# A change to a kernel

A Trainium2 kernel in raw Bass for eight cores. Each change is traced through the code before it is run; then its result is given, and at the end why.

## The inputs

From the reference program:

~~~python
kernel_name = 'mk_sandwich_d2_jaxref_1024_82a218'
~~~

The reference program's inputs, by name, type and shape, before any split over the cores:

~~~text
L0_attn_x: float32 [16, 2048, 1024]
L0_attn_ln1_w: float32 [1024]
L0_attn_ln1_b: float32 [1024]
L0_attn_ln2_w: float32 [1024]
L0_attn_ln2_b: float32 [1024]
L0_attn_time_decay: float32 [1024]
L0_attn_time_first: float32 [1024]
L0_attn_time_mix_k: float32 [1, 1, 1024]
L0_attn_time_mix_v: float32 [1, 1, 1024]
L0_attn_time_mix_r: float32 [1, 1, 1024]
L0_attn_w_key: float32 [1024, 1024]
L0_attn_w_value: float32 [1024, 1024]
L0_attn_w_recept: float32 [1024, 1024]
L0_attn_w_output: float32 [1024, 1024]
L0_attn_f_time_mix_k: float32 [1, 1, 1024]
L0_attn_f_time_mix_r: float32 [1, 1, 1024]
L0_attn_f_w_key: float32 [1024, 4096]
L0_attn_f_w_recept: float32 [1024, 1024]
L0_attn_f_w_value: float32 [4096, 1024]
L0_ffn_W_r: float32 [1024, 1024]
L0_ffn_W_k: float32 [1024, 1024]
L0_ffn_W_v: float32 [1024, 1024]
L0_ffn_mu_r: float32 [1024]
L0_ffn_mu_k: float32 [1024]
L1_attn_w_qkv: float32 [1024, 3072]
L1_attn_w_out: float32 [1024, 1024]
L1_ffn_W_r: float32 [1024, 1024]
L1_ffn_W_k: float32 [1024, 1024]
L1_ffn_W_v: float32 [1024, 1024]
L1_ffn_mu_r: float32 [1024]
L1_ffn_mu_k: float32 [1024]
~~~

## The kernel

This version passes the check below. Parts that the changes do not touch are left out, as marked.

~~~python
import contextlib
import numpy as np
import concourse.bass as bass
import concourse.mybir as mybir
F32 = mybir.dt.float32
BF16 = mybir.dt.bfloat16
AF = mybir.ActivationFunctionType
ALU = mybir.AluOpType
D = 1024
EPS = 1e-5
class Signal:
    def __init__(self, nc, stack, name):
        self.h = stack.enter_context(nc.semaphore(name))
        self.n = 0
        self.b = 0
    def up(self, by=1):
        self.n += by
        return self.h
class Tables:
    def __init__(self):
        self.now = None
# ... lines 22 to 25 left out
class Signals:
    NAMES = (
        "ident",
        "w_ld0", "w_ld1", "w_ld2", "w_ld3", "w_cast", "prm",
        "x_ld0", "x_ld1", "c_ld0", "c_ld1", "r_ld",
        "st0", "st1", "st2", "st3",
        "bn", "var", "std", "lnr", "ybf", "tp", "yt", "aff",
        "dif", "mix", "k_ps", "k_ev", "v_ps", "v_ev", "r_ps", "r_ev",
# ... lines 34 to 40 stand in the diff
        self.every = [Signal(nc, stack, n) for n in self.NAMES]
        for n, s in zip(self.NAMES, self.every):
            self.__setattr__(n, s)
# ... lines 44 to 50 left out
def ln_vector(v, S, xs, st, ag, ve, nb, k):
    nt = len(xs)
    for i, x in enumerate(xs):
        v.bn_stats(st[:, 12 * i:12 * i + 6], x[:, 0:512]).then_inc(S.bn.up(), 1)
        v.bn_stats(st[:, 12 * i + 6:12 * i + 12], x[:, 512:1024]).then_inc(S.bn.up(), 1)
    v.wait_ge(S.bn.h, S.bn.n)
    for i in range(nt):
        v.bn_aggr(ag[:, 2 * i:2 * i + 2], st[:, 12 * i:12 * i + 12]).then_inc(S.bn.up(), 1)
    v.wait_ge(S.bn.h, S.bn.n)
    v.tensor_scalar(ve, ag[:, 1:2 * nt:2], EPS, None, ALU.add).then_inc(S.var.up(), 1)
    v.wait_ge(S.std.h, S.std.b + k + 1)
    v.reciprocal(ve, ve).then_inc(S.bn.up(), 1)
    v.wait_ge(S.bn.h, S.bn.n)
    v.scalar_tensor_tensor(nb, ag[:, 0:2 * nt:2], -1.0, ve, ALU.mult, ALU.mult).then_inc(S.lnr.up(), 1)
def ln_root(a, S, ve, k):
    S.tables.use(a, "sqrt_and_others")
    a.wait_ge(S.var.h, S.var.b + k + 1)
    a.activation(ve, ve, AF.Sqrt).then_inc(S.std.up(), 1)
    a.wait_ge(S.lnr.h, S.lnr.b + k + 1)
def rows(ap):
    return ap.rearrange("(r p) c -> r p c", p=128)
def stats_rows(v, S, x, st, i):
    v.bn_stats(st[:, 12 * i:12 * i + 6], x[0]).then_inc(S.bn.up(), 1)
    v.bn_stats(st[:, 12 * i + 6:12 * i + 12], x[1]).then_inc(S.bn.up(), 1)
def stats_end(v, S, st, ag, nm, nt):
    v.wait_ge(S.bn.h, S.bn.n)
    for i in range(nt):
        v.bn_aggr(ag[:, 2 * i:2 * i + 2], st[:, 12 * i:12 * i + 12]).then_inc(S.bn.up(), 1)
    v.wait_ge(S.bn.h, S.bn.n)
    v.tensor_scalar(nm, ag[:, 0:2 * nt:2], -1.0, None, ALU.mult).then_inc(S.var.up(), 1)
def stats_vector(v, S, xs, st, ag, nm, k):
    nt = len(xs)
    if k >= 2:
        v.wait_ge(S.std.h, S.std.b + (2 + nt) * (k - 1))
    for i, x in enumerate(xs):
        stats_rows(v, S, x, st, i)
    stats_end(v, S, st, ag, nm, nt)
def stats_scalar(a, S, ag, nm, ve, nb, eps, nt, k):
    S.tables.use(a, "natural_log_exp_and_others")
    a.wait_ge(S.var.h, S.var.b + k + 1)
    a.activation(ve, ag[:, 1:2 * nt:2], AF.Ln, bias=eps[:, 0:1]).then_inc(S.std.up(), 1)
    a.wait_ge(S.std.h, S.std.n)
    a.activation(ve, ve, AF.Exp, scale=-0.5).then_inc(S.std.up(), 1)
    a.wait_ge(S.std.h, S.std.n)
# ... lines 95 to 100 stand in the diff
class MixerMem:
    def __init__(self, nc):
        self.top = 0
        def at(name, shape, dt):
            size = 4 if dt == F32 else 2
            for n in shape[1:]:
                size *= n
            t = nc.alloc_sbuf_tensor_at("A" + name, shape, dt, offset=MEM0 + self.top)
            self.top += (size + 31) // 32 * 32
            return t
        self.wk, self.wv, self.wr, self.wo = [at(n, [128, 8, 1024], BF16) for n in ("wk", "wv", "wr", "wo")]
        self.xt = at("xt", [128, 4, 1024], F32)
        self.xr = at("xr", [128, 4, 1024], F32)
        self.ybf = at("ybf", [128, 4, 1024], BF16)
        self.yT = at("yT", [128, 8, 513], BF16)
        self.diff = at("diff", [128, 8, 512], BF16)
        self.mixk = at("mixk", [128, 8, 512], BF16)
        self.mixv = at("mixv", [128, 8, 512], BF16)
        self.mixr = at("mixr", [128, 2, 8, 512], BF16)
        self.ek = at("ek", [128, 3, 512], F32)
        self.d1n = at("d1n", [128, 2, 512], F32)
        self.ab = at("ab", [128, 2, 2, 513], F32)
        self.den = at("den", [128, 4, 512], F32)
        self.mp = at("mp", [128, 8, 512], F32)
        self.sr = at("sr", [128, 4, 512], BF16)
        self.mT = at("mT", [128, 8, 512], BF16)
        self.carry = at("carry", [128, 8, 2], F32)
        self.prm = at("prm", [128, 7, 8], F32)
        self.eu8 = at("eu8", [128, 8], F32)
        self.dk8 = at("dk8", [128, 8], F32)
        self.st = at("st", [128, 2, 48], F32)
        self.ag = at("ag", [128, 2, 8], F32)
        self.nm = at("nm", [128, 2, 4], F32)
        self.ve = at("ve", [128, 3, 4], F32)
        self.nb = at("nb", [128, 3, 4], F32)
        self.vs = at("vs", [128, 2, 4], F32)
        self.ns = at("ns", [128, 2, 4], F32)
        self.zero = at("zero", [128, 8], BF16)
        self.eps = at("eps", [128, 2], F32)
def stage_wkv(nc, block, S, ident, M, x_in, z_out, wk_d, wv_d, wr_d, wo_d, prm_d):
# ... lines 141 to 147 left out
    x_rows, z_rows = rows(x_in), rows(z_out)
    xld = (S.c_ld0, S.c_ld1, S.z_ld0, S.z_ld1)
    zst = (S.o_st0, S.o_st1, S.o_st2, S.o_st3)
    NS = 8
    NR = 4 * NS
    def sync(e):
        stage_entry(e, stand)
        def load(q):
            if q > 0:
                e.wait_ge(S.ybf.h, S.ybf.b + 4 * q)
            for i in range(4):
                e.dma_start(out=M.xt[:, i, :], in_=x_rows[q * 4 + i]).then_inc(S.x_ld0.up(16), 16)
# ... lines 160 to 182 left out
    def vector(v):
# ... lines 184 to 188 left out
        def stats(q):
            v.wait_ge(S.x_ld0.h, S.x_ld0.b + 64 * (q + 1))
            stats_vector(v, S, [halves(M.xt[:, i, :]) for i in range(4)], M.st[:, q % 2], M.ag[:, q % 2],
                         M.nm[:, q % 2], q)
        def mix(to, j, sig, cb):
# ... lines 194 to 271 left out
    def scalar(a):
# ... lines 273 to 278 left out
        def norm(q):
            vs, ns = M.vs[:, q % 2], M.ns[:, q % 2]
            S.tables.use(a, "natural_log_exp_and_others")
            a.wait_ge(S.var.h, S.var.b + q + 1)
            a.wait_ge(S.ybf.h, S.ybf.n)
            a.wait_ge(S.oln.h, S.oln.n)
            a.activation(vs, M.ag[:, q % 2, 1:8:2], AF.Ln, bias=M.eps[:, 1:2], scale=1.0 + EPS).then_inc(S.lnr.up(), 1)
            a.wait_ge(S.lnr.h, S.lnr.n)
            a.activation(vs, vs, AF.Exp, scale=-0.5).then_inc(S.lnr.up(), 1)
            a.wait_ge(S.lnr.h, S.lnr.n)
            for i in range(4):
                a.activation(ns[:, i:i + 1], M.nm[:, q % 2, i:i + 1], AF.Identity, scale=vs[:, i:i + 1]).then_inc(S.lnr.up(), 1)
            stats_scalar(a, S, M.ag[:, q % 2], M.nm[:, q % 2], M.ve[:, q % 3], M.nb[:, q % 3], M.eps, 4, q)
            a.wait_ge(S.lnr.h, S.lnr.n)
            if q > 0:
                a.wait_ge(S.tp.h, S.tp.b + 8 * q)
            for i in range(4):
                a.activation(M.ybf[:, i, :], M.xt[:, i, :], AF.Identity, bias=ns[:, i:i + 1],
                             scale=vs[:, i:i + 1]).then_inc(S.ybf.up(), 1)
        def turned(q):
# ... lines 299 to 305 left out
            for cb in range(8):
                a.wait_ge(S.tp.h, S.tp.b + q * 8 + cb + 1)
                a.activation(M.yT[:, cb, 1:513], pT[cb % 2][:, 0:4, :].rearrange("p a q -> p (a q)"), AF.Identity,
                             bias=M.prm[:, 1, cb:cb + 1], scale=M.prm[:, 0, cb:cb + 1]).then_inc(S.yt.up(), 1)
# ... lines 310 to 315 left out
        def y(r):
            p, i = r // 4, r % 4
            a.wait_ge(xld[r % 4].h, xld[r % 4].b + 16 * (r // 4 + 1))
            a.activation(M.xr[:, r % 4, :], M.xr[:, r % 4, :], AF.Identity, bias=M.nb[:, p % 3, i:i + 1],
                         scale=M.ve[:, p % 3, i:i + 1]).then_inc(S.oln.up(), 1)
# ... lines 321 to 467 left out
class FfnMem:
    def __init__(self, nc):
        def at(name, off, shape, dt):
            return nc.alloc_sbuf_tensor_at("F" + name, shape, dt, offset=MEM0 + off)
        self.fk = at("fk", 0, [128, 8, 4096], BF16)
        self.fr = at("fr", 65536, [128, 8, 1024], BF16)
        self.fv = at("fv", 81920, [128, 32, 1024], BF16)
        self.actb = at("actb", 139264, [128, 3, 4, 512], BF16)
        self.xt = at("xt", 151552, [128, 4, 1024], F32)
        self.yT = at("yT", 167936, [128, 8, 513], BF16)
        self.mixk = at("mixk", 176160, [128, 8, 512], BF16)
        self.ybf = at("ybf", 184352, [128, 4, 1024], BF16)
        self.diff = at("diff", 192544, [128, 2, 512], BF16)
        self.mixr = at("mixr", 194592, [128, 8, 512], BF16)
        self.srfb = at("srfb", 202784, [128, 2, 1024], BF16)
        self.st = at("st", 206880, [128, 2, 48], F32)
        self.ag = at("ag", 207264, [128, 2, 8], F32)
        self.nm = at("nm", 207328, [128, 2, 4], F32)
        self.ve = at("ve", 207360, [128, 2, 4], F32)
        self.nb = at("nb", 207392, [128, 2, 4], F32)
        self.prm = at("prm", 207424, [128, 4, 8], F32)
        self.zero = at("zero", 207552, [128, 8], BF16)
        self.eps = at("eps", 207584, [128, 1], F32)
        self.relu = at("relu", 207616, [128, 2, 512], F32)
        self.actc = at("actc", 0, [128, 2, 8, 2048], BF16)
        self.zc = at("zc", 151552, [128, 2, 4, 1024], F32)
        self.xr = at("xr", 184352, [128, 2, 1024], F32)
        self.gate = at("gate", 192544, [128, 2, 512], F32)
        self.srfc = at("srfc", 196640, [128, 4, 1024], BF16)
# ... lines 497 to 505 left out
def stage_ffn(nc, block, S, ident, M, x_in, z_in, x_out, act_d, srf_d, fk_d, fr_d, fv_d, prm_d, next_wv, next_rest):
# ... lines 507 to 512 left out
    z_rows, x_rows, o_rows = rows(z_in), rows(x_in), rows(x_out)
# ... lines 514 to 521 left out
    NS = 8
# ... lines 523 to 525 left out
    def sync(e):
        stage_entry(e, stand)
        def load(q):
            if q > 0:
                e.wait_ge(S.ybf.h, S.ybf.b + 4 * q)
            for i in range(4):
                e.dma_start(out=M.xt[:, i, :], in_=z_rows[q * 4 + i]).then_inc(S.x_ld0.up(16), 16)
# ... lines 533 to 606 left out
    def vector(v):
# ... lines 608 to 610 left out
        def norm_in(q):
            v.wait_ge(S.x_ld0.h, S.x_ld0.b + 64 * (q + 1))
            stats_vector(v, S, [halves(M.xt[:, i, :]) for i in range(4)], M.st[:, q % 2], M.ag[:, q % 2],
                         M.nm[:, q % 2], q)
# ... lines 615 to 668 left out
    def scalar(a):
        stage_entry(a, stand)
        a.wait_ge(S.step.h, S.step.b + 2)
        def root(k):
            a.wait_ge(S.ybf.h, S.ybf.n)
            a.wait_ge(S.oln.h, S.oln.n)
            ve, nb = M.ve[:, k % 2], M.nb[:, k % 2]
            stats_scalar(a, S, M.ag[:, k % 2], M.nm[:, k % 2], ve, nb, M.eps, 4, k)
            return ve, nb
        def norm_in(q, i, ve, nb):
            a.activation(M.ybf[:, i, :], M.xt[:, i, :], AF.Identity, bias=nb[:, i:i + 1],
                         scale=ve[:, i:i + 1]).then_inc(S.ybf.up(), 1)
        def turned(q):
# ... lines 682 to 686 left out
            for cb in range(8):
                a.wait_ge(S.tp.h, S.tp.b + q * 8 + cb + 1)
                a.activation(M.yT[:, cb, 1:513], pT[cb % 2][:, 0:4, :].rearrange("p a q -> p (a q)"), AF.Identity,
                             bias=M.prm[:, 1, cb:cb + 1], scale=M.prm[:, 0, cb:cb + 1]).then_inc(S.yt.up(), 1)
        ve, nb = root(0)
# ... lines 692 to 695 left out
        for q in range(NS):
            for ft in range(32):
# ... lines 698 to 702 left out
                if q + 1 < NS:
                    if ft == 15:
                        ve, nb = root(q + 1)
# ... lines 706 to 718 left out
        for u in range(NS):
            ve, nb = root(NS + u)
            for i in range(4):
                a.activation(M.zc[:, u % 2, i, :], M.zc[:, u % 2, i, :], AF.Identity, bias=nb[:, i:i + 1],
                             scale=ve[:, i:i + 1]).then_inc(S.oln.up(), 1)
# ... lines 724 to 741 left out
    def tensor(t):
        stage_entry(t, stand)
        wld = (S.p_ld7, S.p_ld8, S.p_ld9, S.p_ld10)
        def turn(q):
            for cb in range(8):
# ... lines 747 to 749 left out
                for i in range(4):
                    if cb == 0:
                        t.wait_ge(S.ybf.h, S.ybf.b + q * 4 + i + 1)
                    ins = t.transpose(pT[cb % 2][:, i, :], M.ybf[:, i, cb * 128:cb * 128 + 128], ident[:])
                ins.then_inc(S.tp.up(), 1)
        turn(0)
        for q in range(NS):
            for ft in range(32):
# ... lines 758 to 762 left out
                for ct in range(8):
                    if ft == 0:
                        t.wait_ge(S.mix.h, S.mix.b + q * 16 + ct + 1)
# ... lines 766 to 772 left out
            for g in range(8):
# ... lines 774 to 777 left out
                for ct in range(8):
                    if g == 0:
                        t.wait_ge(S.mix.h, S.mix.b + q * 16 + 8 + ct + 1)
# ... lines 781 to 800 left out
    block.sync(sync)
    block.vector(vector)
    block.scalar(scalar)
# ... lines 804 to 810 stand in the diff
        self.mixk = at("mixk", 32768, [128, 2, 8, 512], BF16)
        self.mixr = at("mixr", 49152, [128, 8, 512], BF16)
# ... lines 813 to 841 stand in the diff
    pK = [mem.enter_context(nc.psum_tensor(P + f"pK{i}", [128, 512], F32)) for i in range(3)]
    mem.close()
    wr, wk, wv = M.w
    x_rows, o_rows = rows(x_in), rows(x_out)
    xld = (S.c_ld0, S.c_ld1)
    NS = 8
# ... lines 848 to 852 left out
    def sync(e):
        stage_entry(e, stand)
        e.dma_start(out=M.mur[:], in_=mu_d[0]).then_inc(S.prm.up(16), 16)
        e.dma_start(out=M.muk[:], in_=mu_d[1]).then_inc(S.prm.up(16), 16)
        def load(q):
            if q > 0:
                e.wait_ge(S.ybf.h, S.ybf.b + 4 * q)
            for i in range(4):
                e.dma_start(out=M.xt[:, i, :], in_=x_rows[q * 4 + i]).then_inc(S.x_ld0.up(16), 16)
        def again(q, i):
            r = q * 4 + i
            if r >= 2:
                e.wait_ge(S.res.h, S.res.b + r - 1)
            e.dma_start(out=M.xr[:, i % 2, :], in_=x_rows[r]).then_inc(xld[i % 2].up(16), 16)
# ... lines 867 to 877 stand in the diff
                store(p - 1, 0)
                again(p - 1, 2)
                store(p - 1, 1)
# ... lines 881 to 883 left out
        e.wait_ge(S.st0.h, S.st0.n)
    def vector(v):
        stage_entry(v, stand)
        v.memset(M.zero[:], 0.0).then_inc(S.step.up(), 1)
        v.memset(M.eps[:], EPS).then_inc(S.step.up(), 1)
        def norm_in(q):
            k = norms.index(f"in{q}")
            v.wait_ge(S.x_ld0.h, S.x_ld0.b + 64 * (q + 1))
            stats_vector(v, S, [halves(M.xt[:, i, :]) for i in range(4)], M.st[:, k % 2], M.ag[:, k % 2],
                         M.nm[:, k % 2], k)
        def mixes(q, cb):
# ... lines 895 to 900 left out
            if i >= 2:
                v.wait_ge(S.mix.h, S.mix.b + 2 * i - 2)
            d = M.diff[:, i % 2, :]
            v.tensor_sub(d, M.yT[:, cb, 1:513], M.yT[:, cb, 0:512]).then_inc(S.dif.up(), 1)
            v.wait_ge(S.dif.h, S.dif.n)
            v.scalar_tensor_tensor(M.mixr[:, cb, :], d, M.mur[:, cb:cb + 1], M.yT[:, cb, 0:512],
# ... lines 907 to 913 stand in the diff
            mixes(0, cb)
# ... lines 915 to 920 stand in the diff
                    v.wait_ge(S.v_ps.h, S.v_ps.b + p * 8)
                ru = M.relu[:, dt % 2, :]
                v.tensor_mul(M.act[:, dt, :], ru, ru).then_inc(S.act.up(), 1)
# ... lines 924 to 926 left out
            v.wait_ge(S.std.h, S.std.b + 6 * (k - 1))
            for g in range(8):
                mt, nh = g // 2, g % 2
                v.wait_ge(S.v_ps.h, S.v_ps.b + p * 8 + g + 1)
                if g == 0:
                    v.wait_ge(S.r_ev.h, S.r_ev.b + p * 8 + 8)
                    if p > 0:
                        v.wait_ge(S.st0.h, S.st0.b + 64 * p)
                v.tensor_mul(M.outf[:, mt, nh * 512:nh * 512 + 512], M.sr[:, mt, nh * 512:nh * 512 + 512],
                             pG[(p * 16 + 8 + g) % 3][:]).then_inc(S.v_ev.up(), 1)
                if nh == 1:
# ... lines 938 to 940 left out
                    stats_rows(v, S, halves(M.outf[:, mt, :]), M.st[:, k % 2], mt)
            stats_end(v, S, M.st[:, k % 2], M.ag[:, k % 2], M.nm[:, k % 2], 4)
    def scalar(a):
        stage_entry(a, stand)
        a.wait_ge(S.step.h, S.step.b + 2)
        def root(name):
            k = norms.index(name)
            a.wait_ge(S.ybf.h, S.ybf.n)
            a.wait_ge(S.oln.h, S.oln.n)
            ve, nb = M.ve[:, k % 2], M.nb[:, k % 2]
            stats_scalar(a, S, M.ag[:, k % 2], M.nm[:, k % 2], ve, nb, M.eps, 4, k)
            return ve, nb
        def norm_in(q):
            ve, nb = root(f"in{q}")
            if q > 0:
                a.wait_ge(S.tp.h, S.tp.b + 8 * q)
            for i in range(4):
                a.activation(M.ybf[:, i, :], M.xt[:, i, :], AF.Identity, bias=nb[:, i:i + 1],
                             scale=ve[:, i:i + 1]).then_inc(S.ybf.up(), 1)
        def out(i, ve, nb):
            a.activation(M.outf[:, i, :], M.outf[:, i, :], AF.Identity, bias=nb[:, i:i + 1],
                         scale=ve[:, i:i + 1]).then_inc(S.oln.up(), 1)
        def turned(q):
            if q > 0:
                a.wait_ge(S.mix.h, S.mix.b + 16 * q)
            a.wait_ge(S.yt.h, S.yt.n)
            a.copy(M.yT[:, :, 0:1], M.zero[:].unsqueeze(2) if q % 4 == 0 else M.yT[:, :, 512:513]).then_inc(S.yt.up(), 1)
            a.wait_ge(S.yt.h, S.yt.n)
# ... lines 969 to 975 stand in the diff
            if p > 0:
                ve, nb = root(f"out{p - 1}")
            S.tables.use(a, "sigmoid_and_others")
            for g in range(8):
                mt, nh = g // 2, g % 2
                if p > 0 and g < 4:
                    out(g, ve, nb)
# ... lines 983 to 987 left out
            for dt in range(8):
                n = p * 8 + dt
                a.wait_ge(S.k_ps.h, S.k_ps.b + n + 1)
                if n >= 2:
                    a.wait_ge(S.act.h, S.act.b + n - 1)
# ... lines 993 to 998 stand in the diff
    def gpsimd(g):
        stage_entry(g, stand)
        prefetch(g)
        for r in range(4 * NS):
# ... lines 1003 to 1005 left out
            g.tensor_add(M.outf[:, i, :], M.outf[:, i, :], M.xr[:, i % 2, :]).then_inc(S.res.up(), 1)
    def tensor(t):
        stage_entry(t, stand)
        def turn(q):
            for cb in range(8):
# ... lines 1011 to 1013 left out
                for i in range(4):
                    if cb == 0:
                        t.wait_ge(S.ybf.h, S.ybf.b + q * 4 + i + 1)
                    ins = t.transpose(pT[cb % 2][:, i, :], M.ybf[:, i, cb * 128:cb * 128 + 128], ident[:])
                ins.then_inc(S.tp.up(), 1)
# ... lines 1019 to 1027 left out
        for p in range(NS):
            if p == 0:
                t.wait_ge(S.p_ld4.h, S.p_ld4.n)
            for g in range(8):
                mt, nh = g // 2, g % 2
                ps = bank(p * 16 + g)
                for ct in range(8):
                    if g == 0:
                        t.wait_ge(S.mix.h, S.mix.b + p * 16 + 2 * ct + 2)
# ... lines 1037 to 1062 left out
    block.sync(sync)
    block.vector(vector)
    block.scalar(scalar)
    block.gpsimd(gpsimd)
    block.tensor(tensor)
class AttnMem:
    def __init__(self, nc):
        def at(name, off, shape, dt):
            return nc.alloc_sbuf_tensor_at("L" + name, shape, dt, offset=MEM0 + off)
        self.kT = at("kT", 0, [128, 8, 2048], BF16)
        self.qT = at("qT", 32768, [128, 8, 2048], BF16)
        self.vres = at("vres", 65536, [128, 16, 1040], BF16)
        self.osum = at("osum", 98816, [128, 16, 1024], BF16)
        self.xt = at("xt", 98816, [128, 2, 4, 1024], F32)
        self.wqkv = at("wqkv", 131584, [128, 8, 3072], BF16)
        self.odg = at("odg", 131584, [128, 2, 2, 4, 1040], BF16)
        self.vwin = at("vwin", 131584, [128, 16, 1040], BF16)
        self.ptb = at("ptb", 164864, [128, 3, 2, 512], BF16)
        self.obuf = at("obuf", 171008, [128, 2, 2, 2, 512], BF16)
# ... lines 1082 to 1096 stand in the diff
def load_wqkv(g, S, M, wqkv_d):
    for part, sig in ((1024, S.p_ld0), (0, S.p_ld1), (2048, S.p_ld2)):
# ... lines 1099 to 1106 stand in the diff
    pQ = [mem.enter_context(nc.psum_tensor(N + f"pQ{i}", [128, 512], F32)) for i in range(6)]
    mem.close()
    x_rows = x_in.rearrange("(s i g) d -> s g i d", s=2, g=4)
    xld = (S.x_ld0, S.x_ld1)
    wld = (S.p_ld0, S.p_ld1, S.p_ld2)
    xt, ybf, yT = M.xt, M.ybf, M.yT
# ... lines 1113 to 1119 stand in the diff
                e.dma_start(out=xt[:, g % 2, i, :],
                            in_=x_rows[s, g, i * 128:i * 128 + 128, :]).then_inc(xld[g % 2].up(16), 16)
    def vector(v):
        stage_entry(v, stand)
        if s == 0:
            v.memset(M.eps[:], EPS).then_inc(S.dif.up(), 1)
            v.memset(M.vres[:, :, 64:1040:65], 3.0).then_inc(S.dif.up(), 1)
        def norm(g):
# ... lines 1128 to 1134 stand in the diff
            for dt in range(8):
                v.wait_ge(S.k_ps.h, S.k_ps.b + g * 24 + dt + 1)
                v.tensor_copy(M.kT[:, dt, g:2048:4], pQ[(g * 24 + dt) % 6][:]).then_inc(S.k_ev.up(), 1)
# ... lines 1138 to 1142 left out
    def scalar(a):
# ... lines 1144 to 1146 left out
        def norm(g):
            pr = g % 2
            a.wait_ge(S.ybf.h, S.ybf.n)
            stats_scalar(a, S, ag[:, pr], nm[:, pr], ve[:, pr], nb[:, pr], M.eps, 4, g)
            if g > 0:
                a.wait_ge(S.tp.h, S.tp.b + g * 8)
            for i in range(4):
                a.activation(ybf[:, i, :], xt[:, pr, i, :], AF.Identity, bias=nb[:, pr, i:i + 1],
                             scale=ve[:, pr, i:i + 1]).then_inc(S.ybf.up(), 1)
        def turned(g):
            for cb in range(8):
# ... lines 1158 to 1164 stand in the diff
                norm(g + 1)
            for dt in range(8):
                a.wait_ge(S.k_ps.h, S.k_ps.b + g * 24 + 8 + dt + 1)
                a.activation(M.qT[:, dt, g * 512:g * 512 + 512], pQ[(g * 24 + 8 + dt) % 6][:], AF.Identity,
                             scale=0.125).then_inc(S.r_ev.up(), 1)
            if g < 3:
                turned(g + 1)
    def tensor(t):
        stage_entry(t, stand)
        def turn(g):
            for cb in range(8):
                if g * 8 + cb >= 2:
                    t.wait_ge(S.yt.h, S.yt.b + g * 8 + cb - 1)
                for i in range(4):
                    if cb == 0:
                        t.wait_ge(S.ybf.h, S.ybf.b + g * 4 + i + 1)
                    ins = t.transpose(pT[cb % 2][:, i, :], ybf[:, i, cb * 128:cb * 128 + 128], ident[:])
                ins.then_inc(S.tp.up(), 1)
# ... lines 1183 to 1193 left out
        for g in range(4):
            pr = g % 2
            for j in range(16):
# ... lines 1197 to 1199 left out
                po = bank(g * 24 + j)
                for ct in range(8):
                    if j == 0:
                        t.wait_ge(S.yt.h, S.yt.b + g * 8 + ct + 1)
                    ins = t.matmul(po, M.wqkv[:, ct, col:col + 128], yT[:, pr, ct, :], start=(ct == 0), stop=(ct == 7))
# ... lines 1205 to 1209 left out
            for j in range(8):
                mt, nh = j // 2, j % 2
                po = bank(g * 24 + 16 + j)
                for ct in range(8):
                    ins = t.matmul(po, yT[:, pr, ct, mt * 128:mt * 128 + 128],
                                   M.wqkv[:, ct, 2048 + nh * 512:2048 + nh * 512 + 512], start=(ct == 0), stop=(ct == 7))
                ins.then_inc(S.k_ps.up(), 1)
    block.sync(sync)
# ... lines 1218 to 1224 stand in the diff
    psc = [mem.enter_context(nc.psum_tensor(N + f"psc{i}", [128, 2, 512], F32)) for i in range(2)]
    poR = [mem.enter_context(nc.psum_tensor(N + f"poR{i}", [128, 512], F32)) for i in range(2)]
    poD = [mem.enter_context(nc.psum_tensor(N + f"poD{i}", [128, 512], F32)) for i in range(2)]
# ... lines 1228 to 1230 left out
    x_rows = x_in.rearrange("(s i g) d -> s g i d", s=2, g=4)
    o_rows = x_out.rearrange("(s i g) d -> s g i d", s=2, g=4)
# ... lines 1233 to 1235 left out
    wst = (S.st0, S.st1)
    xld = (S.x_ld0, S.x_ld1, S.c_ld0, S.c_ld1)
    ost = (S.o_st0, S.o_st1, S.o_st2, S.o_st3)
# ... lines 1239 to 1243 left out
    def sync(e):
# ... lines 1245 to 1249 left out
        for m in range(16):
            w = window(m)
            e.wait_ge(S.scl.h, S.scl.b + 4 * m + 4)
            for r in range(4):
# ... lines 1254 to 1259 stand in the diff
                e.wait_ge(S.res.h, S.res.b + r - 3)
                e.dma_start(out=o_rows[s, (r - 4) // 4, i * 128:i * 128 + 128, :],
                            in_=M.att[:, i, :]).then_inc(ost[i].up(16), 16)
            e.dma_start(out=M.xo[:, i, :], in_=x_rows[s, g, i * 128:i * 128 + 128, :]).then_inc(xld[i].up(16), 16)
# ... lines 1264 to 1269 left out
    def vector(v):
        stage_entry(v, stand)
        for n in range(WU):
            w, half = n // 2, n % 2
            po = (poR, poD)[n % 2]
            v.wait_ge(S.po.h, S.po.b + n + 1)
            if n >= 2:
                v.wait_ge(S.scl.h, S.scl.n)
            for hb in range(2):
                v.reciprocal(M.rs[:, n % 2, hb * 4:hb * 4 + 4],
                             po[hb][:, 64:260:65]).then_inc(S.rden.up(), 1)
# ... lines 1281 to 1283 left out
            to = M.oL[:, w % 2, half * 512:half * 512 + 512].rearrange("p (j b c) -> p j b c", b=2, c=64)
            for hb in range(2):
                v.tensor_mul(to[:, :, hb, :], po[hb][:, 0:260].rearrange("p (j c) -> p j c", c=65)[:, :, 0:64],
                             M.rs[:, n % 2, hb * 4:hb * 4 + 4].unsqueeze(2).to_broadcast([128, 4, 64])).then_inc(S.scl.up(), 1)
        def turned(p):
            it, hp = pairs[p]
            for kind in range(2):
                v.wait_ge(S.ot.h, S.ot.b + 2 * p + kind + 1)
                to = M.odg[:, it % 2, kind, :, hp * 130:hp * 130 + 130].rearrange("p i (b c) -> p b i c", c=65)
                v.tensor_copy(to, poB[kind][:, 0:528].rearrange("p (b i c) -> p b i c", b=2, c=66)[:, :, :, 0:65]
                              ).then_inc(S.og.up(), 1)
        def scaled(it, ib):
            v.wait_ge(S.og.h, S.og.n)
            for kind in range(2):
# ... lines 1298 to 1301 left out
                v.tensor_mul(o[:, :, 0:64], o[:, :, 0:64],
                             r.unsqueeze(2).to_broadcast([128, 16, 64])).then_inc(S.scl.up(), 1)
            v.wait_ge(S.scl.h, S.scl.n)
        for p, (it, hp) in enumerate(pairs):
            v.wait_ge(S.po.h, S.po.b + WU + 16 * p + 4)
            if p > 0:
                v.wait_ge(S.ob.h, S.ob.n)
            for hb in range(2):
                v.tensor_copy(M.dsb[0:65, hb, :], poD[hb][0:65, :]).then_inc(S.po_d.up(), 1)
            v.wait_ge(S.po_d.h, S.po_d.n)
            if p >= 2:
                v.wait_ge(S.ot.h, S.ot.b + 2 * p - 2)
            v.tensor_copy(M.obuf[0:65, p % 2, 0], M.dsb[0:65]).then_inc(S.ob.up(), 1)
            if p > 0:
                if hp == 1 and it >= 2:
                    v.wait_ge(S.o3.h, S.o3.b + 8 * (it - 1))
# ... lines 1318 to 1320 left out
            for hb in range(2):
                v.wait_ge(S.po.h, S.po.b + WU + 16 * p + 16)
                v.tensor_add(M.obuf[0:65, p % 2, 1, hb], poR[hb][0:65, :], M.dsb[0:65, hb, :]).then_inc(S.ob.up(), 1)
        turned(31)
        def turned4(it):
            for cb in range(4, 8):
                v.wait_ge(S.tp.h, S.tp.b + it * 8 + cb + 1)
                v.tensor_copy(M.oT[:, it % 2, cb, :], poB[cb % 2][:, 0:512]).then_inc(S.yt.up(), 1)
        turned4(0)
        for it in range(4):
            for mt in range(4):
                r = it * 4 + mt
                if mt == 2 and it < 3:
# ... lines 1334 to 1339 stand in the diff
                v.wait_ge(S.oln.h, S.oln.b + 2 * r + 2)
                v.wait_ge(xld[mt].h, xld[mt].b + 16 * (it + 1))
                v.tensor_add(M.att[:, mt, :], M.att[:, mt, :], M.xo[:, mt, :]).then_inc(S.res.up(), 1)
    def scalar(a):
        stage_entry(a, stand)
        S.tables.use(a, "natural_log_exp_and_others")
        for n in range(NU):
            a.wait_ge(S.sc.h, S.sc.b + n + 1)
            if n >= 3:
                a.wait_ge(S.po.h, S.po.b + n - 2)
            a.activation(M.ptb[:, n % 3].rearrange("p a q -> p (a q)"),
                         psc[n % 2][:].rearrange("p a q -> p (a q)"), AF.Exp).then_inc(S.pt.up(), 1)
        def turned4(it):
            for cb in range(4):
                a.wait_ge(S.tp.h, S.tp.b + it * 8 + cb + 1)
                a.copy(M.oT[:, it % 2, cb, :], poB[cb % 2][:, 0:512]).then_inc(S.aff.up(), 1)
        turned4(0)
        for it in range(4):
            for mt in range(4):
# ... lines 1359 to 1364 stand in the diff
                if r >= 4:
                    a.wait_ge(ost[mt].h, ost[mt].b + 16 * it)
                for nh in range(2):
                    a.activation(M.att[:, mt, nh * 512:nh * 512 + 512], slots[r % 3][nh], AF.Identity,
                                 bias=M.nb[:, pr, 0:1], scale=M.ve[:, pr, 0:1]).then_inc(S.oln.up(), 1)
    def gpsimd(g):
        stage_entry(g, stand)
        for a in range(8):
            g.dma_start(out=M.wout[:, a, :], in_=wout_d[a * 128:a * 128 + 128, :]).then_inc(S.p_ld3.up(16), 16)
        for q in wst:
            g.wait_ge(q.h, q.b + 512)
        for it in range(4):
            for ib in range(4):
                o = M.osum[:, it * 4 + ib, :].rearrange("p (h c) -> p h c", c=64)
                for kind in range(2):
                    g.wait_ge(S.scl.h, S.scl.b + 2 * WU + (it * 4 + ib) * 2 + kind + 1)
                    if kind:
                        g.wait_ge(S.o3.h, S.o3.n)
                    g.tensor_add(o, o, M.odg[:, it % 2, kind, ib, :].rearrange("p (h c) -> p h c", c=65)[:, :, 0:64]
                                 ).then_inc(S.o3.up(), 1)
        g.wait_ge(S.o3.h, S.o3.n)
        prefetch(g)
    def tensor(t):
        stage_entry(t, stand)
        def scores(n):
# ... lines 1390 to 1405 left out
            ins.then_inc(S.sc.up(), 1)
        def windows(n):
            w, half = window(n // 2), n % 2
            po = (poR, poD)[n % 2]
            if n % 8 == 0:
                t.wait_ge(wld[n // 8].h, wld[n // 8].n)
            if n >= 2:
                t.wait_ge(S.scl.h, S.scl.b + 2 * (n - 1))
# ... lines 1414 to 1418 left out
            ins.then_inc(S.po.up(), 1)
        def values(n):
# ... lines 1421 to 1423 left out
            po = poD if j < 4 else poR
# ... lines 1425 to 1464 left out
        def turn4(it):
            for cb in range(8):
# ... lines 1467 to 1477 left out
                ins.then_inc(S.tp.up(), 1)
# ... lines 1479 to 1494 left out
    block.sync(sync)
    block.vector(vector)
    block.scalar(scalar)
    block.gpsimd(gpsimd)
    block.tensor(tensor)
# ... lines 1500 to 1502 left out
def build_fused():
    nc = bass.Bass("TRN2", target_bir_lowering=False)
    x_in = _ap(nc, "x_in", [4096, 1024])
# ... lines 1506 to 1514 left out
    g_w = [_ap(nc, n, [1024, 1024]) for n in ("g_wrT", "g_wkT", "g_wvT")]
    g_mu = [_ap(nc, n, [128, 8]) for n in ("g_mur", "g_muk")]
    h_w = [_ap(nc, n, [1024, 1024]) for n in ("h_wrT", "h_wkT", "h_wvT")]
    h_mu = [_ap(nc, n, [128, 8]) for n in ("h_mur", "h_muk")]
    wqkv = _ap(nc, "wqkv", [1024, 3072])
# ... lines 1520 to 1524 left out
    x1 = _ap(nc, "x1", [4096, 1024], F32, kind="Internal")
    x2 = _ap(nc, "x2", [4096, 1024], F32, kind="Internal")
    x3 = _ap(nc, "x3", [4096, 1024], F32, kind="Internal")
    stack = contextlib.ExitStack()
    S = Signals(nc, stack)
    ident = stack.enter_context(nc.sbuf_tensor("ident", [128, 128], BF16))
    with nc.Block() as block:
        @block.gpsimd
        def _(g):
            g.memset(ident[:], 0.0).then_inc(S.ident.up(), 1)
            g.wait_ge(S.ident.h, 1)
            g.affine_select(out=ident[:], in_=ident[:], compare_op=ALU.not_equal, fill=1.0, base=0,
# ... lines 1537 to 1554 stand in the diff
    return np.ascontiguousarray(np.asarray(v, np.float32).reshape(8, 128).T)
def _cc(a):
    return np.ascontiguousarray(np.asarray(a, np.float32))
def kernel(**inp):
# ... lines 1559 to 1562 left out
    shared = {
# ... lines 1564 to 1584 left out
        "wqkv": _cc(inp["L1_attn_w_qkv"]), "wout": _cc(inp["L1_attn_w_out"]),
# ... lines 1586 to 1592 left out
    res = run_bass_kernel_spmd(
        nc, [{"x_in": s, **shared} for s in shards],
# ... lines 1595 to 1598 left out
~~~

## The check

Each version is built for the chip and then run in the instruction-level simulator with its race detector on. The run must end, and the outputs must be finite and agree with the reference within bounds. A version can fail by a data race, a semaphore race, a deadlock, NaN or inf, wrong values, a read of memory that it has not written, or a refusal by the build. The simulator fills memory that was never written with NaN and refuses most reads of bytes that still belong to an earlier tile.

## Change 1, to the kernel above

~~~diff
--- before.py
+++ after.py
@@ -34,7 +34,7 @@
         "rl", "act", "omul", "oln", "res", "step",
         "scan", "den", "rden", "mt",
         "vt", "vaug", "vdil", "p_ld0", "p_ld1", "p_ld2", "p_ld3", "p_ld4", "p_ld5", "p_ld6", "p_ld7", "p_ld8", "p_ld9", "p_ld10", "p_ld11", "p_ld12", "p_ld13",
-        "z_ld0", "z_ld1", "a_ld0", "a_ld1", "o_st0", "o_st1", "o_st2", "o_st3", "po_d", "sc", "pt", "po", "ob", "ot", "og", "scl", "ol", "o3",
+        "z_ld0", "z_ld1", "a_ld0", "a_ld1", "e_ld", "e_bn", "e_var", "e_std", "e_y", "o_st0", "o_st1", "o_st2", "o_st3", "po_d", "sc", "pt", "po", "ob", "ot", "og", "scl", "ol", "o3",
     )
     def __init__(self, nc, stack):
         self.tables = Tables()
@@ -95,6 +95,28 @@
     for i in range(nt):
         a.activation(nb[:, i:i + 1], nm[:, i:i + 1], AF.Identity, scale=ve[:, i:i + 1]).then_inc(S.std.up(), 1)
     a.wait_ge(S.std.h, S.std.n)
+class Early:
+    def __init__(self, S, x_rows, xt, ybf, st, ag, nm, ve, nb):
+        self.S, self.x_rows, self.xt, self.ybf_t = S, x_rows, xt, ybf
+        self.st, self.ag, self.nm, self.ve, self.nb = st, ag, nm, ve, nb
+        self.bn, self.var, self.std, self.tables = S.e_bn, S.e_var, S.e_std, S.tables
+    def load(self, e):
+        for i in range(4):
+            e.dma_start(out=self.xt[:, i, :], in_=self.x_rows[i]).then_inc(self.S.e_ld.up(16), 16)
+    def stats(self, v):
+        v.wait_ge(self.S.e_ld.h, self.S.e_ld.n)
+        stats_vector(v, self, [halves(self.xt[:, i, :]) for i in range(4)], self.st, self.ag, self.nm, 0)
+    def norm(self, a, eps):
+        stats_scalar(a, self, self.ag, self.nm, self.ve, self.nb, eps, 4, 0)
+        for i in range(4):
+            a.activation(self.ybf_t[:, i, :], self.xt[:, i, :], AF.Identity, bias=self.nb[:, i:i + 1],
+                         scale=self.ve[:, i:i + 1]).then_inc(self.S.e_y.up(), 1)
+    def counted(self):
+        S = self.S
+        S.x_ld0.b -= 64
+        S.var.b -= 1
+        S.std.b -= 6
+        S.ybf.b -= 4
 def halves(x):
     return (x[:, 0:512], x[:, 512:1024])
 MEM0 = 16800
@@ -804,7 +826,7 @@
     block.gpsimd(gpsimd)
     block.tensor(tensor)
 class CmixMem:
-    def __init__(self, nc, P, w_at):
+    def __init__(self, nc, P, w_at, x_at):
         def at(name, off, shape, dt):
             return nc.alloc_sbuf_tensor_at(P + name, shape, dt, offset=MEM0 + off)
         self.w = [at(n, off, [128, 8, 1024], BF16) for n, off in zip(("wr", "wk", "wv"), w_at)]
@@ -813,29 +835,31 @@
         self.act = at("act", 57344, [128, 8, 512], BF16)
         self.sr = at("sr", 81920, [128, 4, 1024], F32)
         self.outf = at("outf", 98304, [128, 4, 1024], F32)
-        self.xt = at("xt", 114688, [128, 4, 1024], F32)
-        self.ybf = at("ybf", 180736, [128, 4, 1024], BF16)
-        self.yT = at("yT", 188928, [128, 8, 513], BF16)
-        self.diff = at("diff", 197152, [128, 2, 512], BF16)
-        self.xr = at("xr", 199200, [128, 2, 1024], F32)
-        self.st = at("st", 207392, [128, 2, 48], F32)
-        self.ag = at("ag", 207776, [128, 2, 8], F32)
-        self.nm = at("nm", 207840, [128, 2, 4], F32)
-        self.ve = at("ve", 207872, [128, 2, 4], F32)
-        self.nb = at("nb", 207904, [128, 2, 4], F32)
-        self.mur = at("mur", 207936, [128, 8], F32)
-        self.muk = at("muk", 207968, [128, 8], F32)
-        self.zero = at("zero", 208000, [128, 8], BF16)
-        self.eps = at("eps", 208032, [128, 1], F32)
-        self.relu = at("relu", 208064, [128, 2, 512], F32)
+        self.xt = at("xt", x_at, [128, 4, 1024], F32)
+        self.ybf = at("ybf", 197152, [128, 4, 1024], BF16)
+        self.yT = at("yT", 180736, [128, 8, 513], BF16)
+        self.diff = at("diff", 209440, [128, 2, 512], BF16)
+        self.xr = at("xr", 188960, [128, 2, 1024], F32)
+        self.st = at("st", 211488, [128, 2, 48], F32)
+        self.ag = at("ag", 211872, [128, 2, 8], F32)
+        self.nm = at("nm", 211936, [128, 2, 4], F32)
+        self.ve = at("ve", 211968, [128, 2, 4], F32)
+        self.nb = at("nb", 212000, [128, 2, 4], F32)
+        self.mur = at("mur", 212032, [128, 8], F32)
+        self.muk = at("muk", 212064, [128, 8], F32)
+        self.zero = at("zero", 212096, [128, 8], BF16)
+        self.eps = at("eps", 212128, [128, 1], F32)
+        self.relu = at("relu", 205344, [128, 2, 512], F32)
 def load_one(g, w, d, sig):
     for a in range(8):
         g.dma_start(out=w[:, a, :], in_=d[a * 128:a * 128 + 128, :]).then_inc(sig.up(16), 16)
 def load_cmix(g, S, M, w_d):
     for w, d, sig in zip(M.w, w_d, (S.p_ld4, S.p_ld5, S.p_ld6)):
         load_one(g, w, d, sig)
-def stage_cmix(nc, block, S, ident, P, M, x_in, x_out, w_d, mu_d, prefetch):
+def stage_cmix(nc, block, S, ident, P, M, x_in, x_out, w_d, mu_d, prefetch, early=None, following=None):
     stand = S.new_stage()
+    if early:
+        early.counted()
     mem = contextlib.ExitStack()
     pT = [mem.enter_context(nc.psum_tensor(P + f"pT{i}", [128, 8, 128], BF16)) for i in range(2)]
     pG = [mem.enter_context(nc.psum_tensor(P + f"pG{i}", [128, 512], F32)) for i in range(3)]
@@ -867,11 +891,16 @@
         def store(q, i):
             e.wait_ge(S.res.h, S.res.b + q * 4 + i + 1)
             e.dma_start(out=o_rows[q * 4 + i], in_=M.outf[:, i, :]).then_inc(S.st0.up(16), 16)
-        load(0)
+        if not early:
+            load(0)
         load(1)
         for p in range(NS + 1):
             if p + 2 < NS:
                 load(p + 2)
+            if p == NS - 1 and following:
+                e.wait_ge(S.st0.h, S.st0.n)
+                e.wait_ge(S.ybf.h, S.ybf.b + 4 * NS)
+                following.load(e)
             if p > 0:
                 again(p - 1, 0)
                 again(p - 1, 1)
@@ -907,7 +936,8 @@
                                    ALU.mult, ALU.add).then_inc(S.mix.up(), 1)
             v.scalar_tensor_tensor(M.mixk[:, q % 2, cb, :], d, M.muk[:, cb:cb + 1], M.yT[:, cb, 0:512],
                                    ALU.mult, ALU.add).then_inc(S.mix.up(), 1)
-        norm_in(0)
+        if not early:
+            norm_in(0)
         norm_in(1)
         v.wait_ge(S.prm.h, S.prm.b + 32)
         for cb in range(8):
@@ -915,6 +945,9 @@
         for p in range(NS):
             if p + 2 < NS:
                 norm_in(p + 2)
+            if p == NS - 1 and following:
+                v.wait_ge(S.mix.h, S.mix.n)
+                following.stats(v)
             for dt in range(8):
                 v.wait_ge(S.rl.h, S.rl.b + p * 8 + dt + 1)
                 if dt == 0 and p > 0:
@@ -969,7 +1002,8 @@
             for cb in range(8):
                 a.wait_ge(S.tp.h, S.tp.b + q * 8 + cb + 1)
                 a.copy(M.yT[:, cb, 1:513], pT[cb % 2][:, 0:4, :].rearrange("p a q -> p (a q)")).then_inc(S.yt.up(), 1)
-        norm_in(0)
+        if not early:
+            norm_in(0)
         turned(0)
         norm_in(1)
         for p in range(NS):
@@ -993,6 +1027,9 @@
                 a.activation(M.relu[:, dt % 2, :], pK[n % 3][:], AF.Relu).then_inc(S.rl.up(), 1)
             if p + 2 < NS:
                 norm_in(p + 2)
+            if p == NS - 1 and following:
+                a.wait_ge(S.tp.h, S.tp.b + 8 * NS)
+                following.norm(a, M.eps)
         ve, nb = root(f"out{NS - 1}")
         for i in range(4):
             out(i, ve, nb)
@@ -1082,15 +1119,21 @@
         self.rs = at("rs", 179200, [128, 2, 64], F32)
         self.yT = at("yT", 180736, [128, 2, 8, 512], BF16)
         self.wout = at("wout", 180736, [128, 8, 1024], BF16)
-        self.ybf = at("ybf", 197120, [128, 4, 1024], BF16)
-        self.oL = at("oL", 197120, [128, 2, 1024], BF16)
-        self.dsb = at("dsb", 201216, [128, 2, 512], F32)
-        self.st = at("st", 205312, [128, 2, 48], F32)
-        self.ag = at("ag", 205696, [128, 2, 8], F32)
-        self.ve = at("ve", 205760, [128, 2, 4], F32)
-        self.nb = at("nb", 205792, [128, 2, 4], F32)
-        self.nm = at("nm", 205824, [128, 2, 4], F32)
-        self.eps = at("eps", 205856, [128, 1], F32)
+        self.ybf = at("ybf", 197152, [128, 4, 1024], BF16)
+        self.oL = at("oL", 197152, [128, 2, 1024], BF16)
+        self.dsb = at("dsb", 201248, [128, 2, 512], F32)
+        self.st = at("st", 209440, [128, 2, 48], F32)
+        self.ag = at("ag", 209824, [128, 2, 8], F32)
+        self.ve = at("ve", 209888, [128, 2, 4], F32)
+        self.nb = at("nb", 209920, [128, 2, 4], F32)
+        self.nm = at("nm", 209952, [128, 2, 4], F32)
+        self.eps = at("eps", 209984, [128, 1], F32)
+        self.first = [at("first0", 115200, [128, 4, 1024], F32), at("first1", 82176, [128, 4, 1024], F32)]
+        self.est = at("est", 210016, [128, 48], F32)
+        self.eag = at("eag", 210208, [128, 8], F32)
+        self.enm = at("enm", 210240, [128, 4], F32)
+        self.eve = at("eve", 210272, [128, 4], F32)
+        self.enb = at("enb", 210304, [128, 4], F32)
         self.oT = at("oT", 0, [128, 2, 8, 512], BF16)
         self.xo = at("xo", 16384, [128, 4, 1024], F32)
         self.att = at("att", 32768, [128, 4, 1024], F32)
@@ -1099,8 +1142,13 @@
         for a in range(8):
             g.dma_start(out=M.wqkv[:, a, part:part + 1024],
                         in_=wqkv_d[a * 128:a * 128 + 128, part:part + 1024]).then_inc(sig.up(16), 16)
-def stage_qkv(nc, block, S, ident, s, M, x_in):
+def early_qkv(S, s, M, x_in):
+    x_rows = x_in.rearrange("(s i g) d -> s g i d", s=2, g=4)
+    return Early(S, [x_rows[s, 0, i * 128:i * 128 + 128, :] for i in range(4)], M.first[s], M.ybf, M.est[:], M.eag[:],
+                 M.enm[:], M.eve[:], M.enb[:])
+def stage_qkv(nc, block, S, ident, s, M, x_in, early):
     stand = S.new_stage()
+    early.counted()
     mem = contextlib.ExitStack()
     N = f"L{s}"
     pT = [mem.enter_context(nc.psum_tensor(N + f"pT{i}", [128, 8, 128], BF16)) for i in range(2)]
@@ -1113,7 +1161,7 @@
     st, ag, nm, ve, nb = M.st, M.ag, M.nm, M.ve, M.nb
     def sync(e):
         stage_entry(e, stand)
-        for g in range(4):
+        for g in range(1, 4):
             if g >= 2:
                 e.wait_ge(S.ybf.h, S.ybf.b + 4 * (g - 1))
             for i in range(4):
@@ -1128,7 +1176,6 @@
             pr = g % 2
             v.wait_ge(xld[pr].h, xld[pr].b + 64 * (g // 2 + 1))
             stats_vector(v, S, [halves(xt[:, pr, i, :]) for i in range(4)], st[:, pr], ag[:, pr], nm[:, pr], g)
-        norm(0)
         for g in range(4):
             if g < 3:
                 norm(g + 1)
@@ -1158,7 +1205,6 @@
                 a.wait_ge(S.tp.h, S.tp.b + g * 8 + cb + 1)
                 a.copy(yT[:, g % 2, cb, :],
                        pT[cb % 2][:, 0:4, :].rearrange("p a q -> p (a q)")).then_inc(S.yt.up(), 1)
-        norm(0)
         turned(0)
         for g in range(4):
             if g < 3:
@@ -1218,7 +1264,7 @@
     block.vector(vector)
     block.scalar(scalar)
     block.tensor(tensor)
-def stage_attn(nc, block, S, ident, s, M, x_in, x_out, wout_d, prefetch):
+def stage_attn(nc, block, S, ident, s, M, x_in, x_out, wout_d, prefetch, following):
     stand = S.new_stage()
     mem = contextlib.ExitStack()
     N = f"L{s}D"
@@ -1254,6 +1300,7 @@
                 e.dma_start(out=M.osum[32 * (w % 4):32 * (w % 4) + 32, 4 * r + w // 4, :],
                             in_=M.oL[32 * r:32 * r + 32, m % 2, :]).then_inc(wst[m % 2].up(16), 16)
         e.wait_ge(S.po.h, S.po.b + NU)
+        following.load(e)
         for r in range(16):
             g, i = r // 4, r % 4
             if r >= 4:
@@ -1334,6 +1381,8 @@
                     turned4(it + 1)
                 if it == 0:
                     scaled(3, mt)
+                if r == 6:
+                    following.stats(v)
                 pr = r % 2
                 v.wait_ge(S.r_ps.h, S.r_ps.b + r + 1)
                 stats_vector(v, S, [slots[r % 3]], M.st[:, pr], M.ag[:, pr], M.nm[:, pr, 0:1], r)
@@ -1359,6 +1408,8 @@
                 r = it * 4 + mt
                 if mt == 2 and it < 3:
                     turned4(it + 1)
+                if r == 8:
+                    following.norm(a, M.eps)
                 pr = r % 2
                 a.wait_ge(S.oln.h, S.oln.n)
                 stats_scalar(a, S, M.ag[:, pr], M.nm[:, pr], M.ve[:, pr, 0:1], M.nb[:, pr], M.eps, 1, r)
@@ -1537,18 +1588,21 @@
                             pattern=[[-1, 128]], channel_multiplier=1).then_inc(S.ident.up(), 1)
         stage_wkv(nc, block, S, ident, MixerMem(nc), x_in, z_scr, wk, wv, wr, wo, p1p)
         F = FfnMem(nc)
-        G = CmixMem(nc, "G", (0, 16384, 65536))
-        H = CmixMem(nc, "H", (131584, 147968, 164352))
+        G = CmixMem(nc, "G", (0, 16384, 65536), 114688)
+        H = CmixMem(nc, "H", (131584, 147968, 164352), 65536)
         M = AttnMem(nc)
         stage_ffn(nc, block, S, ident, F, x_in, z_scr, x1, actT, srf, fwk, frc, fwv, p2p,
                   lambda g: load_one(g, G.w[2], g_w[2], S.p_ld6),
                   lambda g: (load_one(g, G.w[0], g_w[0], S.p_ld4), load_one(g, G.w[1], g_w[1], S.p_ld5)))
-        stage_cmix(nc, block, S, ident, "G", G, x1, x2, g_w, g_mu, lambda g: load_wqkv(g, S, M, wqkv))
+        L = [early_qkv(S, s, M, x2) for s in range(2)]
+        E = Early(S, rows(x3)[0:4], H.xt, H.ybf, H.st[:, 0], H.ag[:, 0], H.nm[:, 0], H.ve[:, 0], H.nb[:, 0])
+        stage_cmix(nc, block, S, ident, "G", G, x1, x2, g_w, g_mu, lambda g: load_wqkv(g, S, M, wqkv), None, L[0])
         for s in range(2):
-            stage_qkv(nc, block, S, ident, s, M, x2)
+            stage_qkv(nc, block, S, ident, s, M, x2, L[s])
             stage_attn(nc, block, S, ident, s, M, x2, x3, wout,
-                       (lambda g: load_cmix(g, S, H, h_w)) if s else (lambda g: load_wqkv(g, S, M, wqkv)))
-        stage_cmix(nc, block, S, ident, "H", H, x3, out, h_w, h_mu, lambda g: None)
+                       (lambda g: load_cmix(g, S, H, h_w)) if s else (lambda g: load_wqkv(g, S, M, wqkv)),
+                       E if s else L[1])
+        stage_cmix(nc, block, S, ident, "H", H, x3, out, h_w, h_mu, lambda g: None, E)
     stack.close()
     return nc
 def _pack8(v):
~~~

### Trace

1. Hunks in order.
 - `NAMES` gains `e_ld`, `e_bn`, `e_var`, `e_std`, `e_y`.
 - `Early` is new: it loads, normalises and writes `ybf` for the first group of the next stage. `counted()` lowers `x_ld0.b`, `var.b`, `std.b` and `ybf.b` by 64, 1, 6 and 4.
 - `CmixMem` gets `x_at` and moves `ybf`, `yT`, `diff`, `xr`, the statistics and `relu`.
 - `stage_cmix` gets `early` and `following`. The first load, `norm_in(0)` on vector and on scalar become conditional, and the following stage's work enters at `p == NS - 1`.
 - `AttnMem` moves `ybf`, `oL`, `dsb` and the statistics, and adds `first`, `est`, `eag`, `enm`, `eve`, `enb`.
 - `stage_qkv` drops group 0's load and both `norm(0)` calls.
 - `stage_attn` adds `following.load` after all `po`, `stats` at r = 6 and `norm` at r = 8.
 - `build_fused` makes `L[0]`, `L[1]`, `E` and passes them along.

2. Are the lowered bases consistent in H? The waits give these values, with B the original base.
 - `norm_in(1)` on vector waits `x_ld0.b + 128`, which is B + 64, the first in-stage load.
 - Scalar k = 1 waits `var.b + 2`, which is B + 1.
 - `load(1)` waits `ybf.b + 4`, which is B, so it relies on the early norm having finished. `load(2)` waits B + 4, the end of group 1.
 - `stats_vector` with k = 2 waits `std.b + 6`, which is B; with k = 3, which is `out0`, vector's own wait `S.std.b + 6 * (k - 1)` gives B + 6.

 The early readers of slot 0 ran in the earlier stage on `e_std` and `e_y`, and each engine starts with `stage_entry(…, stand)`. The body of `new_stage` is left out; the new names are in `every`. The arithmetic agrees.

3. The same for qkv. Group 1 waits `x_ld1.b + 64`, and `x_ld1` is not lowered; group 2 waits `x_ld0.b + 128` = B + 64, its first in-stage load; group 3 waits `x_ld1.b + 128`. Group 2's load waits `ybf.b + 4` = B and fills `xt` slot 0, which the early group does not use. Group 3 waits B + 4, the end of group 1 in slot 1. These counts close.

4. Can the G handover deadlock? At p = 7, sync waits `st0.n`, the stores issued by p = 6, and `ybf.b + 32`. Those stores need output norms up to out5, and scalar runs `root("out5")` at p = 6. Vector's `following.stats` waits `e_ld` at p = 7, after scalar's last `norm_in` has become possible. Scalar's early norm waits `tp.b + 64`, which needs only the last transposes. No cycle appears in the printed lines.

5. Bytes in G. `first[0]` is 115200 to 131584. It overlaps `G.xt` (114688 to 131072), whose last readers are the `ybf` activations that `e.wait_ge(S.ybf.h, S.ybf.b + 4 * NS)` covers. It touches neither `outf`, which ends at 114688, nor `wqkv`, which starts at 131584. `est` to `enb` (210016 to 210320) lie in `G.diff` (209440 to 211488), and `v.wait_ge(S.mix.h, S.mix.n)` precedes their first write. `M.ybf` equals `G.ybf` at 197152, covered by the `tp` wait.

6. Space is near the limit. The highest end is `G.eps`: 212128 + 4, plus `MEM0` 16800, gives 228932. The Trainium skill's SBUF page gives 224 KiB per partition, 229376 bytes. `relu` ends at 205344 + 4096 = 209440, exactly where `diff` starts. It fits; `MEM0` leaves the scratch below as before.

7. Bytes in attention for s = 0: `following` is `L[1]`, with `first[1]` at 82176 to 98560. `vres` starts at 65536 with 16 rows of 1040 bf16, 2080 bytes each, so it ends at 98816. Since 82176 − 65536 = 16640 = 8 × 2080, the load covers `vres` rows 8 to 14 whole and most of row 15. Is the time safe? `e.wait_ge(S.po.h, S.po.b + NU)` precedes the load, so the value matmuls that read `vres` have finished. No race is visible here.

8. Is anything in `vres` still needed after that wait? The values themselves are rewritten by qkv for s = 1. The columns at 64, 129, … 1039 are not values: `v.memset(M.vres[:, :, 64:1040:65], 3.0)` writes them, under `if s == 0:`. The diff leaves that guard alone. For s = 1 nothing printed writes them again. The eviction lines 1138 to 1142 are left out; pQ holds 512 value columns per half, with no constant column to supply. In the old version these columns survived from s = 0 to s = 1, since `xt` began at 98816, beyond `vres`.

9. What do those columns hold at s = 1? `first[1]` is fp32 x2, read back as bf16. Row 8 begins exactly at `first[1]`'s start, so a bf16 element at an even index is the low half of an fp32 and one at an odd index is the high half. Column 64 + 65h is even for even h, and 1040 is even, so eight of the sixteen heads in each row read low mantissa bits as a bf16 number. Such bits are close to uniform, so the exponent is all ones about once in 256. With 128 partitions, nearly eight rows and eight heads there are about 8000 such elements, so about thirty are NaN or inf.

10. Where do they go? The column is the softmax denominator: vector takes `reciprocal(M.rs…, po[hb][:, 64:260:65])` and copies 65 rows of `poD` with `M.dsb[0:65, hb, :]`, row 64 being that sum. A NaN weight makes that head's denominators NaN for the queries whose keys reach it, then the scaled output, `osum`, the projection and x3. Even a finite junk column would give wrong denominators.

11. Remaining places. `E` at s = 1 loads `H.xt` at 65536 to 81920, in `vres` after its last use, and x3 rows 0 to 511, written by the s = 0 stage. `M.ybf` over `oL` and `dsb` is written at r = 8, after vector's pair work has fed the projection. `H.ybf` is that same place, and `H.st` at 211488 is clear of `M.enb`.

12. Weighing: the counts, the handover and the space hold. The fault is the load of `first[1]` over the constant columns of `vres`, which only the s = 0 stage sets. It is met on every schedule, in the second half of the sequence. Wrong finite denominators come with it, but reinterpreted low halves make NaN or inf almost certain, so the forecast is a non-finite value; wrong finite values rank second.

Verdict before the run: it produces NaN or inf (chance of passing: 5 in 100).

### Result

The version read memory that it had not written, or went out of bounds.

~~~text
RuntimeError: Attempt to read data for sbuf tensor Lvres_6849 (id: 112) accessed memory that's potentially conflicting with
  - Lfirst1_6870 (line 1108, 
~~~

## Trying a fix

Step 8 found this fault. The message names the refused read, of `Lvres_6849`, and the tensor that still holds the bytes, `Lfirst1_6870`; line 1108 belongs to the latter, and the text is cut after it. The ownership check stops the read before any junk value can spread.

~~~diff
--- before.py
+++ after.py
@@ -1172,5 +1172,5 @@
         if s == 0:
             v.memset(M.eps[:], EPS).then_inc(S.dif.up(), 1)
-            v.memset(M.vres[:, :, 64:1040:65], 3.0).then_inc(S.dif.up(), 1)
+        v.memset(M.vres[:, :, 64:1040:65], 3.0).then_inc(S.dif.up(), 1)
         def norm(g):
             pr = g % 2
~~~

The columns are rewritten in both halves, after the early readers of `first[1]`, and the value evictions cover the rest of each row. The memset leans on `stage_entry` for that order, as `turn(0)` does for `ybf`. The new risk is one more count on `dif` at s = 1: a left-out wait there likely uses the running total or stands under the s = 0 guard. No address moves. A later fault in the H handover could still be hidden, but a pass is likelier. Chance of passing: 84 in 100.

The patched version passed the check.

The run confirms that writing the columns `64:1040:65` in both halves lets the version pass; the patched version was not run on a chip. The patch cures the fault and keeps the overlap of `first[1]` with `vres`, giving up only the single initialisation. The order of the memset after the early readers rests on the body of `stage_entry`, which is left out, as are the value evictions and the scalar entry lines.

## Why change 1 failed

The deciding rule is the check's: most reads of bytes that still belong to another tensor are refused, and this one was. When a tensor is reused in a second pass, every byte of it that another tensor has written in between must be written again before it is read. Before the change `xt` began at 98816, the end of `vres`, so the single memset lasted for both halves. By the code, a chip would be harmed too: reinterpreted x2 data would enter the softmax denominators.

The trace in hindsight. The outcome was not forecast correctly, though the cause was. Step 8 decided it. Step 12 missed in "the forecast is a non-finite value": the checker refused the read before any such value was reported, as the section on the check says it does. The numbers recount: 16640 = 8 × 2080, a top of 228932 bytes, and 128 × 63 = 8064 low-half elements, about 31 of them NaN or inf. Step 8 flagged its dependence on the left-out eviction lines; the results agree with it. Step 7's "value matmuls that read `vres` have finished" rests on the unprinted `NU`.

To carry over. When a new buffer is laid over an existing one that is reused by a second pass, check every part of it that is initialised only on the first pass, and ask which outcome the checker reports first: the refused read comes before the bad numbers.
